# A change to a kernel

A Trainium2 kernel in raw Bass. Each change is traced through the code before it is run; then its result is given, and at the end why.

## The inputs

From the reference program:

~~~python
kernel_name = 'mk_xattn_ffn_d1_seqx_r8_4426e5'
~~~

The reference program's inputs, by name, type and shape:

~~~text
x: float32 [64, 128, 128]
ctx_1024: float32 [64, 120, 128]
mask_BxS2_bf0: bool [64, 120]
L0_xattn_Wq: float32 [128, 128]
L0_xattn_bq: float32 [128]
L0_xattn_Wk: float32 [128, 128]
L0_xattn_bk: float32 [128]
L0_xattn_Wv: float32 [128, 128]
L0_xattn_bv: float32 [128]
L0_xattn_Wo: float32 [128, 128]
L0_xattn_bo: float32 [128]
L0_ffn_Wr: float32 [8, 128]
L0_ffn_W1: float32 [8, 128, 512]
L0_ffn_b1: float32 [8, 512]
L0_ffn_W2: float32 [8, 512, 128]
L0_ffn_b2: float32 [8, 128]
~~~

## The kernel

This version passes the check below. Parts that the changes do not touch are left out, as marked.

~~~python
from contextlib import ExitStack
import concourse.bass as bass
from concourse import mybir
F32 = mybir.dt.float32
F32R = mybir.dt.float32r
U32 = mybir.dt.uint32
I32 = mybir.dt.int32
BF16 = mybir.dt.bfloat16
ALU = mybir.AluOpType
ACT = mybir.ActivationFunctionType
AX = mybir.AxisListType
P = 128
MASKED = -float(2**100)
EPS = 1e-5
class At:
    def __init__(self, quad, phase):
        self.quad, self.phase, self.parity = quad, phase, phase % 2
    def __add__(self, k):
        n = self.phase + k
        return At(self.quad + n // 4 if n // 4 else self.quad, n % 4)
    def count(self, each, more=0):
        return self.quad * (4 * each) + (self.phase * each + more)
    def turns(self, each, more=0):
        return self.quad * each + (each + more)
def moe_attention(nc, x, ctx, mask, maskT, Wq, Wk, bqk, Wv, bv, Wo, bo, Wr, W1, b12, W2, out):
    S, B, D = x.shape
    KL = ctx.shape[2]
    E, _, HID = W1.shape
    H, DH = 16, 8
    G, J = 4, 4
    R = 32
    NHI, NLO, MSK = 3, 7, 11
    NCH = B // 2
    HC = HID // P
    TB = 512
    NTOK = B * S
    TN = TB // P
    NT = (2 * NTOK + E * (TB - 1)) // TB
    REGION = NTOK + TB
    SPARE = E * REGION
    ROW = D + 4
    NOWHERE = 1 << 20
    HEAD = 3
    EARLY = 4
    NQ = B // TN
    SCALE = float(DH) ** -0.5
    N2 = 2 * S
    K2 = 2 * KL
    NK = N2 + K2
    NP = 6
    ND = 4
    NC = 3
    with ExitStack() as st:
        sb = lambda name, shape, dt=F32: st.enter_context(nc.sbuf_tensor(name, shape, dt))
        sem = lambda name: st.enter_context(nc.semaphore(name))
        two = lambda name: [sem(f"{name}{k}") for k in range(2)]
        four = lambda name: [sem(f"{name}{k}") for k in range(4)]
        xres = sb("xres", [P, B, D])
        x2s = sb("x2s", [P, N2])
        xn = [sb(f"xn{k}", [P, 2, D]) for k in range(2)]
        rows = [sb(f"rows{k}", [P, 2, 2, ROW]) for k in range(4)]
        ctxr = [sb(f"ctxr{k}", [P, 2, K2]) for k in range(NC)]
        xT = [sb(f"xT{k}", [P, N2]) for k in range(2)]
        comp = sb("comp", [P, 2 * NK], F32R)
        dense = [sb(f"dense{k}", [P, G, NK], F32R) for k in range(ND)]
        qb = [sb(f"qb{k}", [P, J, G, N2], F32R) for k in range(2)]
        kb = [sb(f"kb{k}", [P, J, G, K2], F32R) for k in range(2)]
        vs_all = [sb(f"vs{k}", [P, 2, H, R]) for k in range(2)]
        vs = [v[0:KL] for v in vs_all]
# ... lines 70 to 106 left out
        taken2 = sb("taken2", [P, E], BF16)
        before = sb("before", [P, E], BF16)
# ... lines 109 to 147 left out
        flat = lambda t, spec: t[:].rearrange(f"{spec} -> p ({spec[2:]})")
        kflat = [flat(kb[k], "p j g n") for k in range(2)]
        qflat = flat(qb[1], "p j g n")
        wtile = [w.rearrange("p (k w n) -> p k w n", k=2, w=2) for w in
# ... lines 152 to 157 left out
        NY = 4
        ybuf = flat(qb[1], "p j g n").bitcast(F32).rearrange("p (k r d) -> p k r d", k=NY, r=2 * TN)
        yin = [ybuf[:, k] for k in range(NY)]
        bank = [st.enter_context(nc.psum_tensor(f"bank{k}", [P, 512], F32)) for k in range(8)]
# ... lines 162 to 168 left out
        w_in, w_in2, wqk_in, bias_in = (sem(k) for k in ("w_in", "w_in2", "wqk_in", "bias_in"))
        dense_set, kb_zero, qb_zero, pad_set = sem("dense_set"), sem("kb_zero"), sem("qb_zero"), sem("pad_set")
        x_in, ctx_in = four("x_in"), [sem(f"ctx_in{k}") for k in range(NC)]
        mask_in, mask_f, mask_dram, mcol_done = sem("mask_in"), sem("mask_f"), sem("mask_dram"), sem("mcol_done")
# ... lines 173 to 176 left out
        tx_full, hx_done, pj_full, hi_done, lo_done, xbo_done = (
            sem(k) for k in ("tx_full", "hx_done", "pj_full", "hi_done", "lo_done", "xbo_done"))
        w_full, w_free = sem("w_full"), sem("w_free")
        dn_in, qblk, kblk, kfirst, mrow = two("dn_in"), two("qblk"), two("kblk"), two("kfirst"), two("mrow")
        v_full, v_taken = sem("v_full"), sem("v_taken")
        nm_full, nm_split = sem("nm_full"), sem("nm_split")
# ... lines 183 to 185 left out
        x2t_full, x2t_taken, rl_full, rl_taken = sem("x2t_full"), sem("x2t_taken"), sem("rl_full"), sem("rl_taken")
        top_max, top_sub, top_exp, pick_chain, share_chain, routed = (
            sem(k) for k in ("top_max", "top_sub", "top_exp", "pick_chain", "share_chain", "routed"))
        pos_full, pos_taken, pos_chain, pos_done, kept = (
            sem(k) for k in ("pos_full", "pos_taken", "pos_chain", "pos_done", "kept"))
# ... lines 191 to 200 left out
        xd = nc.dram_tensor("xd", (SPARE + TB, ROW), F32, kind="Internal").ap()
        yd = nc.dram_tensor("yd", (2 * NTOK, D), F32, kind="Internal").ap()
        wd = nc.dram_tensor("wd", (E, P, 4 * HID), F32R, kind="Internal").ap()
        maskd = nc.dram_tensor("maskd", (B, KL), F32R, kind="Internal").ap()
        out_done = sem("out_done")
        SLOTS = range(-4, NCH + 4)
        XGROUPS = [(0, 1), (1, 2), (2, 4)] + [(a, a + 4) for a in range(4, NCH, 4)]
        XGROUP = {c: i for i, (a, b) in enumerate(XGROUPS) for c in range(a, b)}
        WUNITS = {2 * u: u for u in range(2 * E)}
        def chunk(c):
            return 0 <= c < NCH
        def tiles(eng, body):
            for t in range(-1, 8):
                body(At(t // 4, t % 4), t)
            with eng.Fori(2, NT // 4 - 1) as quad:
                for phase in range(4):
                    body(At(quad, phase), None)
            for t in range(4 * (NT // 4 - 1), NT + 1):
                body(At(t // 4, t % 4), t)
        def alone(eng, semaphore, value):
            if not isinstance(value, int):
                value = eng.to_reg(value)
                eng.wait_ge(ident_done, 2)
            eng.wait_ge(semaphore, value)
        def has(n, ahead):
            return n is None or 0 <= n + ahead < NT
        def after(n, ahead, k):
            return n is None or n + ahead >= k
        block = st.enter_context(nc.Block())
        @block.sync
        def _(sp):
            def load_x(i):
                a, b = XGROUPS[i]
                sp.dma_start(xres[:, 2 * a:2 * b, :], x[:, 2 * a:2 * b, :]).then_inc(x_in[i % 4], 16)
            def load_ctx(p):
                sp.dma_start(ctxr[p % NC][:, :, :], ctx[:, 4 * p:4 * p + 4, :].rearrange("d (c b) k -> d c (b k)", c=2)).then_inc(ctx_in[p % NC], 16)
            def spread_high(c):
                d = dense[c % ND][:]
                if c < ND:
                    sp.wait_ge(dense_set, 2 * (c + 1))
                else:
                    sp.wait_ge(b_full, 8 * (c - ND + 1))
                sp.wait_ge(hi_done, 2 * c + 1)
                sp.dma_start(d[2::4, :, 0:N2].bitcast(F32), comp[:, NK:NK + N2].bitcast(F32)).then_inc(dn_in[c % 2], 16)
                sp.wait_ge(hi_done, 2 * c + 2)
                sp.dma_start(d[2::4, :, N2:NK].bitcast(F32), comp[:, N2:NK].bitcast(F32)).then_inc(dn_in[c % 2], 16)
            def spread_low(c):
                d = dense[c % ND][:]
                sp.wait_ge(lo_done, 2 * c + 1)
                sp.dma_start(d[0::4, :, :].bitcast(F32), comp[:, 0:NK].bitcast(F32)).then_inc(dn_in[c % 2], 16)
                sp.wait_ge(lo_done, 2 * c + 2)
                sp.dma_start(d[1::4, :, :].bitcast(F32), comp[:, NK:2 * NK].bitcast(F32)).then_inc(dn_in[c % 2], 16)
            def mask_rows(c):
                if c == 0:
                    sp.wait_ge(mask_dram, 16)
                sp.wait_ge(kfirst[c % 2], 16 * (c // 2 + 1))
                sp.dma_start(kb[c % 2][MSK:MSK + 1].rearrange("a j g n -> a (j g) n").bitcast(F32),
                             maskd.bitcast(F32)[2 * c:2 * c + 2, :].rearrange("(a g b) k -> a g (b k)", a=1, g=1).to_broadcast([1, G * J, K2])).then_inc(mask_row[c % 2], 16)
            def query_blocks(c):
                if c < 2:
                    sp.wait_ge(qb_zero, c + 1)
                else:
                    sp.wait_ge(b_full, 8 * (c - 1))
                for j in range(J):
                    sp.dma_start(qb[c % 2][R * j:R * j + R, j, :, :].bitcast(F32),
                                 dense[c % ND][R * j:R * j + R, :, 0:N2].bitcast(F32)).then_inc(qblk[c % 2], 16)
            def maxima(c):
                sp.wait_ge(nm_split, 2 * c + 2)
                sp.wait_ge(qblk[c % 2], 64 * (c // 2 + 1))
                for half, row in ((0, NHI), (1, NLO)):
                    sp.dma_start(qb[c % 2][row:row + 1].rearrange("a j g (b q) -> a (j g b) q", b=2).bitcast(F32),
                                 negm[c % 2][:, half, :].bitcast(F32)).then_inc(mrow[c % 2], 16)
# ... lines 273 to 326 left out
            def expert(t):
                return sp.value_load(tab_e[0:1, bass.ds(t.count(1), 1)], min_val=0, max_val=E - 1)
            def load_w1(f, e):
                sp.dma_start(wtile[f.phase][:, :, 0, :].bitcast(F32),
                             wd.bitcast(F32)[bass.ds(e, 1)].rearrange("a p (k w n) -> (a p) k w n", k=2, w=2)[:, :, 0, :]).then_inc(w1_tile[f.phase], 16)
            def load_w2(m, e):
                sp.dma_start(wtile[m.phase][:, :, 1, :].bitcast(F32),
                             wd.bitcast(F32)[bass.ds(e, 1)].rearrange("a p (k w n) -> (a p) k w n", k=2, w=2)[:, :, 1, :]).then_inc(w2_tile[m.phase], 16)
                sp.dma_start(btile[m.phase][:, :], bsb[:, bass.ds(e, 1), :].rearrange("p a c -> p (a c)")).then_inc(b_tile[m.phase], 16)
            def step(t, n):
                def first(m):
                    load_w1(m, expert(m))
                def second(m):
                    load_w2(m, expert(m))
                def load_rows(f):
                    row = sp.value_load(tab_r[0:1, bass.ds(f.count(1), 1)], min_val=0, max_val=SPARE)
                    sp.dma_start(xrow[f.phase][:, :, :],
                                 xd[bass.ds(row, TB), :].rearrange("(p n) w -> p n w", p=P)).then_inc(x_tile[f.phase], 16)
                def routed_to(last):
                    for k in range(4):
                        sp.wait_ge(scat[k], 64 * ((last - k) // 4 + 1))
                if n == -1:
# ... lines 349 to 372 left out
                    load_rows(start[3])
                    return
                for d in (4,):
                    if has(n, d):
# ... lines 377 to 402 left out
            def load_y(k, q):
                sp.dma_start(yin[k], yd.rearrange("(t r) d -> t r d", t=P)[:, bass.ds(q * 2 * TN, 2 * TN), :]).then_inc(y_in[k], 16)
# ... lines 405 to 411 left out
        def _(pool):
# ... lines 413 to 418 left out
            def pads(k):
                g.tensor_copy(dense[k][:, :, 0:N2], ident[:, MSK:MSK + 1].rearrange("p (g a) -> p g a", g=1).to_broadcast([P, G, N2])).then_inc(dense_set, 1)
                g.tensor_copy(dense[k][:, :, N2:NK], ones_k[:, :].rearrange("p (g a) -> p g a", g=1).to_broadcast([P, G, K2])).then_inc(dense_set, 1)
            def set_up():
                for k in range(2):
# ... lines 424 to 444 left out
            def add_bias(c):
                pool.wait_ge(lnx_done, c + 1)
                for b in range(2):
                    xb = xres[:, 2 * c + b:2 * c + b + 1, :]
                    last = g.tensor_tensor(xb, xb, bob[:, :].rearrange("p (a d) -> p a d", a=1), ALU.add)
                last.then_inc(xbo_done, 1)
            def scatter(r, parts):
                if 0 in parts:
                    pool.wait_ge(pos_done, r + 1)
                for bk in parts:
                    g.indirect_dma_start(xd, bass.IndirectOffsetOnAxis(ap=posi[r % 4][:, bk:bk + 1], axis=0),
                                         rows[r % 4][:, bk // 2, bk % 2, :], None,
                                         bounds_check=SPARE - 1, oob_is_err=False).then_inc(scat[r % 4], 16)
# ... lines 458 to 481 left out
            def copy_rows(r):
                pool.wait_ge(ln2_done, r + 1)
                rw = rows[r % 4]
                g.tensor_scalar(rw[:, :, 1, 0:D], rw[:, :, 0, 0:D], 1.0, 0.0, ALU.mult, ALU.add).then_inc(rows2, 1)
                g.tensor_scalar(rw[:, :, :, D:D + 1].bitcast(I32).rearrange("p b k a -> p (b k a)"), idf[:, :], 1.0, 0.0, ALU.mult, ALU.add).then_inc(rows2, 1)
                pool.wait_ge(rows2, 3 * r + 2)
                g.tensor_scalar(idf[:, :], idf[:, :], 1.0, 4.0, ALU.mult, ALU.add).then_inc(rows2, 1)
                pool.wait_ge(rows2, 3 * r + 3)
            def split_weights(u):
                e, w = divmod(u, 2)
                pool.wait_ge(wraw_in[w], 16 * (e + 1))
                if e >= 1:
                    pool.wait_ge(wsave[w], 16 * e)
                g.tensor_scalar(wsp[:, 0, w, :], hid[:, w, :], 1.0, 0.0, ALU.mult, ALU.add).then_inc(wsplit, 1)
                pool.wait_ge(wsplit, 2 * u + 1)
                g.tensor_tensor(wsp[:, 1, w, :], hid[:, w, :], wsp[:, 0, w, :], ALU.subtract).then_inc(wsplit, 1)
            def slot(n):
# ... lines 499 to 519 left out
                if chunk(n - 4):
                    scatter(n - 4, (0, 1) if n < NCH else range(4))
            for n in SLOTS:
                slot(n)
            def keep_places(t, n, d):
                f = t + d
                alone(pool, x_tile[f.phase], f.turns(16))
                if after(n, d, 4):
                    alone(pool, y_out[f.phase], f.turns(64, -64))
                g.tensor_copy(sht[f.phase][:, :], xrow[f.phase][:, :, D + 1])
                g.tensor_copy(idt[f.phase][:, :], xrow[f.phase][:, :, D:D + 1].bitcast(I32).rearrange("p n a -> p (n a)")).then_inc(id_done, 1)
# ... lines 531 to 545 left out
        def _(dve):
            v = nc.vector
            chain = [0]
            def link(ins):
                chain[0] += 1
                ins.then_inc(dve_chain, 1)
                dve.wait_ge(dve_chain, chain[0])
            def put(ins):
                chain[0] += 1
                ins.then_inc(dve_chain, 1)
            def settle():
                dve.wait_ge(dve_chain, chain[0])
            def normalise(w):
                src = small[0][:, :].rearrange("p (h r) -> p h r", h=H)
                dve.wait_ge(ott_full, w + 1)
                v.reciprocal(rden[:].rearrange("p g j -> p (g j)"), src[:, :, DH]).then_inc(rc_done, 1)
                dve.wait_ge(rc_done, w + 1)
                dve.wait_ge(ont_full, w)
                v.tensor_tensor(on[:], src[:, :, 0:DH],
                                rden[:].rearrange("p g (j a) -> p (g j) a", a=1).to_broadcast([P, H, DH]),
                                ALU.mult).then_inc(on_done, 1)
            def residual(w):
                dve.wait_ge(wo_full, w + 1)
                dve.wait_ge(xbo_done, w // 2 + 1)
                xb = xres[:, w:w + 1, :].rearrange("p a d -> p (a d)")
                v.tensor_tensor(xb, small[1][:, 0:D], xb, ALU.add).then_inc(x1_done, 1)
            def low(c):
                dve.wait_ge(hi_done, 2 * c + 2)
                for i, (at, to) in enumerate(((slice(0, N2), 0), (slice(N2, NK), NK + N2))):
                    hi = comp[:, NK:NK + N2] if i == 0 else comp[:, N2:NK]
                    v.scalar_tensor_tensor(comp[:, to:to + at.stop - at.start], narrow[:, at], bias_qk[:, i:i + 1], hi,
                                           ALU.add, ALU.subtract).then_inc(lo_done, 1)
            def best(c, u):
                if not chunk(c):
                    return
                b, gg = divmod(u, G)
                m = 8 * c + u
                dve.wait_ge(w_full, m + 1)
                if u == 0:
                    dve.wait_ge(nm_full, max(c - 1, 0))
                v.tensor_reduce(mx[c % 2][:, :, gg, b], wide[m % 2][:, 0:J * KL].rearrange("p (j k) -> p j k", j=J),
                                op=ALU.max, axis=AX.X).then_inc(w_free, 1)
            def minus_max(c):
                dve.wait_ge(nm_full, c + 1)
                nsrc = small[1][0:J * G * 2, 0:S]
                v.tensor_scalar(negm[c % 2][:, 0, :], nsrc, -1.0, None, ALU.mult).then_inc(nm_split, 1)
                dve.wait_ge(nm_split, 2 * c + 1)
                v.scalar_tensor_tensor(negm[c % 2][:, 1, :], nsrc, -1.0, negm[c % 2][:, 0, :], ALU.mult, ALU.subtract).then_inc(nm_split, 1)
            def todo(n):
                out = []
                if chunk(n + 4):
                    out += [(b, xres[:, 2 * (n + 4) + b:2 * (n + 4) + b + 1, :]) for b in range(2)]
                if chunk(n - 2):
                    out += [(2 + b, xres[:, 2 * (n - 2) + b:2 * (n - 2) + b + 1, :]) for b in range(2)]
                return out
            def moments(n):
                i = n + 4
                if not todo(n):
                    return
                if chunk(n + 4):
                    k = XGROUP[n + 4]
                    dve.wait_ge(x_in[k % 4], 16 * (k // 4 + 1))
                if chunk(n - 2):
                    dve.wait_ge(x1_done, 2 * (n - 2) + 2)
                if i:
                    dve.wait_ge(ag_done, i)
                for b, src in todo(n):
                    last = v.bn_stats(stats[:, b, :], src.rearrange("p a d -> p (a d)"))
                last.then_inc(st_done, 1)
            def gather(n):
                i = n + 4
                if not todo(n):
                    return
                dve.wait_ge(st_done, i + 1)
                if i:
                    dve.wait_ge(nt_done, i)
                for b, _ in todo(n):
                    last = v.bn_aggr(mv[:, b, :], stats[:, b, :])
                last.then_inc(ag_done, 1)
            def route(r, k):
                if not chunk(r):
                    return
                if k == 0:
                    dve.wait_ge(rl_taken, r + 1)
                    v.tensor_copy(pick[:, :].rearrange("p (b k) -> p b k", b=2), tidx[:, :, 0:2]).then_inc(pick_chain, 1)
                elif k == 1:
                    dve.wait_ge(pick_chain, 4 * r + 1)
                    if r:
                        dve.wait_ge(pos_done, r)
                    v.tensor_tensor(hot[:].rearrange("p b k e -> p (b k) e"), pick[:, :].rearrange("p (k a) -> p k a", a=1).to_broadcast([P, 4, E]),
                                    eidx[:].rearrange("p (a e) -> p a e", a=1).to_broadcast([P, 4, E]), ALU.is_equal).then_inc(pick_chain, 1)
                elif k == 2:
                    dve.wait_ge(pick_chain, 4 * r + 2)
                    if r:
                        dve.wait_ge(pos_chain, 3 * r)
                    v.tensor_tensor(taken[:], hot[:, :, 0, :], hot[:, :, 1, :], ALU.add).then_inc(pick_chain, 1)
                elif k == 3:
                    dve.wait_ge(pick_chain, 4 * r + 3)
                    v.tensor_tensor(taken2[:, :], taken[:, 0, :], taken[:, 1, :], ALU.add).then_inc(pick_chain, 1)
                elif k == 4:
                    dve.wait_ge(top_exp, r + 1)
                    v.tensor_reduce(tsum[:, :], tope[:], op=ALU.add, axis=AX.X).then_inc(share_chain, 1)
                elif k == 5:
                    dve.wait_ge(share_chain, 2 * r + 1)
                    v.reciprocal(tinv[:, :], tsum[:, :]).then_inc(share_chain, 1)
                else:
                    dve.wait_ge(share_chain, 2 * r + 2)
                    dve.wait_ge(ln2_done, r + 1)
                    v.tensor_tensor(rows[r % 4][:, :, :, D + 1], tope[:, :, 0:2],
                                    tinv[:].rearrange("p (b a) -> p b a", a=1).to_broadcast([P, 2, 2]),
                                    ALU.mult).then_inc(routed, 1)
            def position(r, k):
                if not chunk(r):
                    return
                if k == 0:
                    dve.wait_ge(pos_full, r + 1)
                    v.tensor_tensor(place[:], narrow[:, pos_at].rearrange("p (b e) -> p b e", b=2),
                                    region[:].rearrange("p (a e) -> p a e", a=1).to_broadcast([P, 2, E]), ALU.add).then_inc(pos_taken, 1)
                    if r == NCH - EARLY:
                        dve.wait_ge(early_full, 1)
                    v.tensor_tensor(before[:, :], before[:, :], taken2[:, :], ALU.add).then_inc(pos_chain, 1)
                elif k == 1:
                    dve.wait_ge(pos_taken, r + 1)
                    for b in range(2):
                        last = v.tensor_tensor(placed[:, 2 * b:2 * b + 2, :], hot[:, b, :, :],
                                               place[:, b:b + 1, :].to_broadcast([P, 2, E]), ALU.mult)
                    last.then_inc(pos_chain, 1)
                elif k == 2:
                    dve.wait_ge(pos_chain, 3 * r + 2)
                    v.tensor_reduce(posf[:, :], placed[:], op=ALU.add, axis=AX.X).then_inc(pos_chain, 1)
                else:
                    dve.wait_ge(pos_chain, 3 * r + 3)
                    if r >= 4:
                        dve.wait_ge(scat[r % 4], 64 * (r // 4))
                    v.tensor_copy(posi[r % 4][:, :], posf[:, :]).then_inc(pos_done, 1)
            def choose(r):
                dve.wait_ge(rl_full, r + 1)
                lg = narrow[:, rl_at].rearrange("p (b e) -> p b e", b=2)
                for b in range(2):
                    last = v.max(top[:, b, :], lg[:, b, :])
                last.then_inc(top_max, 1)
                dve.wait_ge(top_max, r + 1)
                for b in range(2):
                    last = v.max_index(tidx[:, b, :], top[:, b, :], lg[:, b, :])
                last.then_inc(rl_taken, 1)
                v.tensor_tensor(topd[:], top[:], top[:, :, 0:1].to_broadcast([P, 2, E]), ALU.subtract).then_inc(top_sub, 1)
            def early_lead():
                dve.wait_ge(early_full, 1)
                counts = wide[0][0:1, 0:E]
                link(v.max(most[:, :], counts))
                link(v.max_index(most_i[:, :], most[:, :], counts))
                link(v.tensor_copy(lead[:, :], most_i[:, 0:1]))
                put(v.tensor_copy(tab_e[:, 0:HEAD], lead[:, 0:1].to_broadcast([1, HEAD])))
                v.scalar_tensor_tensor(tab_r[:, 0:HEAD], lead[:, 0:1].to_broadcast([1, HEAD]), float(REGION), lead_ofs[:, :],
                                       ALU.mult, ALU.add).then_inc(led, 1)
                link(v.tensor_scalar(lead_at[:, 0:E], eidx[0:1, :], lead[:, 0:1], None, ALU.is_equal))
                put(v.tensor_scalar(lead_row[:, :], lead_at[:, 0:1], float(HEAD * TB), None, ALU.mult))
                put(v.tensor_tensor(lead_step[:, :], lead_at[:, 1:E + 1], lead_at[:, 0:E], ALU.subtract))
                settle()
            def slot(n):
                if chunk(n - 1):
                    normalise(2 * n - 2)
                if chunk(n - 2):
                    residual(2 * n - 3)
                route(n - 4, 0)
                best(n + 1, 4)
                route(n - 4, 1)
                best(n + 1, 5)
                route(n - 4, 2)
                moments(n)
                route(n - 4, 3)
                gather(n)
                position(n - 4, 0)
                best(n + 1, 6)
                best(n + 1, 7)
                position(n - 4, 1)
                route(n - 4, 4)
                if chunk(n - 1):
                    normalise(2 * n - 1)
                if chunk(n + 1):
                    minus_max(n + 1)
                if chunk(n + 3):
                    low(n + 3)
                route(n - 4, 5)
                best(n + 2, 0)
                position(n - 4, 2)
                route(n - 4, 6)
                best(n + 2, 1)
                position(n - 4, 3)
                if chunk(n - 1):
                    residual(2 * n - 2)
                best(n + 2, 2)
                best(n + 2, 3)
                if chunk(n - 3):
                    choose(n - 3)
                if n - 4 == NCH - 1 - EARLY:
                    early_lead()
            dve.wait_ge(ident_done, 2)
            v.tensor_tensor(ones_k[:, :], ident[:, NHI:NHI + 1], ident[:, NLO:NLO + 1], ALU.add).then_inc(pad_set, 1)
            put(v.memset(mv[:], 1.0))
            put(v.memset(lead_at[:], 0.0))
            link(v.memset(stats[:], 1.0))
            v.memset(flat(kb[0], "p j g n").bitcast(F32), 0.0).then_inc(kb_zero, 1)
            def masks():
                dve.wait_ge(mask_in, 32)
                put(v.tensor_copy(maskg[:, :], masku[:, :]))
                put(v.tensor_copy(mcol[:, :], maskuT[:, :]))
                settle()
                v.tensor_scalar(maskf[:, :], maskg[:, :], MASKED, None, ALU.mult).then_inc(mask_f, 1)
                v.tensor_scalar(mcol[:, :], mcol[:, :], MASKED * SCALE, None, ALU.mult).then_inc(mcol_done, 1)
            def router_weights():
                dve.wait_ge(kept, 13)
                put(v.tensor_copy(tri[:, :], trif[:, :]))
                put(v.memset(ones[:, :], 1.0))
                put(v.memset(before[:, :], 0.0))
            def output_bias():
                dve.wait_ge(w_in2, 32)
                dve.wait_ge(bo_done, 1)
                v.tensor_tensor(bob[:, :], heads[:, 0:D], bob[:, :], ALU.add).then_inc(bo_done, 1)
            def lower_x(t):
                dve.wait_ge(xt_hi, t.count(1, 1))
                v.tensor_tensor(xTl[t.parity], bank[4][:, :], xTh[t.parity], ALU.subtract).then_inc(xt_lo, 1)
            for n in SLOTS:
# ... lines 769 to 771 left out
                if n == -3:
                    v.memset(flat(kb[1], "p j g n").bitcast(F32), 0.0).then_inc(kb_zero, 1)
                if n == -2:
                    router_weights()
# ... lines 776 to 794 left out
            def lower(t, c):
                dve.wait_ge(h_val, t.count(HC, c + 1))
                v.tensor_tensor(hhl[:, 1, c, :], hid[:, c % 2, :], hhl[:, 0, c, :], ALU.subtract).then_inc(h_lo, 1)
# ... lines 798 to 818 left out
            def combine(k, it):
                q = it * NY + k
                dve.wait_ge(y_in[k], it * 16 + 16)
                for i, done in enumerate((fin_a, fin_b)):
                    if i:
                        dve.wait_ge(fin_a, q + 1)
                    xb = xres[:, bass.ds(q * TN, TN), :]
                    v.tensor_tensor(xb, yin[k].rearrange("p (b i) d -> p b i d", i=2)[:, :, i, :], xb, ALU.add).then_inc(done, 1)
            with dve.Fori(0, NQ // NY) as it:
                for k in range(NY):
                    combine(k, it)
        @block.scalar
        def _(act):
            a = nc.scalar
            def clear(blocks):
                a.activation(flat(blocks, "p j g n"), ident[:, P - 1:P].to_broadcast([P, J * G * N2]), ACT.Copy, scale=0.0).then_inc(qb_zero, 1)
            for k, w in ((0, Wq), (1, Wk)):
                act.dma_start(wraw[:, k, :], w).then_inc(wqk_in, 16)
            act.wait_ge(ident_done, 2)
            clear(qb[0])
            def exponential(c, t):
                if not chunk(c):
                    return
                i = 8 * c + t
                act.wait_ge(b_full, i + 1)
                if i >= NP:
                    act.wait_ge(pv_done, (i - NP) // 4 + 1)
                if i == 0:
                    act.wait_ge(mcol_done, 1)
                a.activation(pt[i % NP][:].rearrange("p j q -> p (j q)"), scores[t % 2][0:KL, :], ACT.Exp,
                             bias=mcol[:, 2 * c + t // G:2 * c + t // G + 1], scale=SCALE).then_inc(exp_done, 1)
            def take_x(f):
                act.wait_ge(tx_full, f + 1)
                a.activation(xT[f % 2][:, :], small[1][:, 0:N2], ACT.Copy).then_inc(hx_done, 1)
            def high(c):
                act.wait_ge(pj_full, c + 1)
                if c == 0:
                    act.wait_ge(bias_in, 16)
                else:
                    act.wait_ge(dn_in[(c - 1) % 2], 64 * ((c - 1) // 2 + 1))
                a.activation(comp[:, NK:NK + N2], narrow[:, 0:N2], ACT.Identity, bias=bias_qk[:, 0:1]).then_inc(hi_done, 1)
                a.activation(comp[:, N2:NK], narrow[:, N2:NK], ACT.Identity, bias=bias_qk[:, 1:2]).then_inc(hi_done, 1)
            def take_values(c):
                act.wait_ge(v_full, c + 1)
                if c == 0:
                    act.wait_ge(vs_zero, 4)
                if c >= 2:
                    act.wait_ge(pv_done, 2 * (c - 1))
                a.activation(vs[c % 2][:, :, :, 0:DH].rearrange("p b h d -> p (b h) d"),
                             small[0][0:KL, 0:2 * D].rearrange("p (b h d) -> p (b h) d", b=2, h=H), ACT.Copy).then_inc(v_taken, 1)
            def take_heads(w):
                act.wait_ge(pv_done, w + 1)
                if w >= 2:
                    act.wait_ge(ott_full, w - 1)
                a.activation(ots[w % 2][:].rearrange("p g q -> p (g q)"), heads[:, :], ACT.Copy).then_inc(ot_taken, 1)
            def take_on(w):
                act.wait_ge(ont_full, w + 1)
                if w:
                    act.wait_ge(wo_full, w)
                a.activation(onT[:, :], small[1][:, 0:S], ACT.Copy).then_inc(ont_taken, 1)
            def norm_x(n):
                f = n + 4
                act.wait_ge(nt_done, f + 1)
                if f >= 2:
                    act.wait_ge(tx_full, f - 1)
                for b in range(2):
                    last = a.activation(xn[f % 2][:, b, :], xres[:, 2 * f + b, :], ACT.Identity,
                                        bias=shift[:, b:b + 1], scale=ys[1][:, b:b + 1])
                last.then_inc(lnx_done, 1)
            def norm_rows(n):
                r = n - 2
                act.wait_ge(nt_done, n + 5)
                if r >= 4:
                    act.wait_ge(scat[r % 4], 64 * (r // 4))
                for b in range(2):
                    last = a.activation(rows[r % 4][:, b, 0, 0:D], xres[:, 2 * r + b, :], ACT.Identity,
                                        bias=shift[:, 2 + b:3 + b], scale=ys[1][:, 2 + b:3 + b])
                last.then_inc(ln2_done, 1)
            def top_exps(r):
                act.wait_ge(top_sub, r + 1)
                a.activation(tope[:].rearrange("p b e -> p (b e)"), topd[:].rearrange("p b e -> p (b e)"), ACT.Exp).then_inc(top_exp, 1)
            def key_blocks(c):
                if c < 2:
                    act.wait_ge(kb_zero, c + 1)
                else:
                    act.wait_ge(w_full, 8 * (c - 1))
                act.wait_ge(dn_in[c % 2], 64 * (c // 2 + 1))
                for j in range(J):
                    act.dma_start(kb[c % 2][R * j:R * j + R, j, :, :].bitcast(F32),
                                 dense[c % ND][R * j:R * j + R, :, N2:NK].bitcast(F32)).then_inc((kblk if j else kfirst)[c % 2], 16)
            def take_rows(r):
                act.wait_ge(x2t_full, r + 1)
                if r:
                    act.wait_ge(rl_full, r)
                a.activation(x2s[:, :], small[0][:, 0:N2], ACT.Copy).then_inc(x2t_taken, 1)
            def slot(n):
                exponential(n, 0)
                if chunk(n - 4):
                    top_exps(n - 4)
                exponential(n, 1)
                if chunk(n + 2):
                    key_blocks(n + 2)
                if chunk(n - 1):
                    take_heads(2 * n - 1)
                if chunk(n - 3):
                    take_rows(n - 3)
                if chunk(n + 3):
                    take_x(n + 3)
                exponential(n, 2)
                exponential(n, 3)
                if chunk(n - 1):
                    take_on(2 * n - 2)
                if chunk(n + 3):
                    high(n + 3)
                exponential(n, 4)
                exponential(n, 5)
                if chunk(n):
                    take_heads(2 * n)
                if chunk(n + 1):
                    take_values(n + 1)
                if chunk(n + 4):
                    norm_x(n)
                exponential(n, 6)
                if chunk(n - 1):
                    take_on(2 * n - 1)
                exponential(n, 7)
                if chunk(n - 2):
                    norm_rows(n)
            def upper_x(t, n, d):
                f = t + d
                act.wait_ge(xt_full, f.count(1, 1))
                if after(n, d, 2):
                    act.wait_ge(h_full, f.count(HC, -HC))
                a.activation(xTh[f.parity], bank[4][:, :], ACT.Copy).then_inc(xt_hi, 1)
            for n in SLOTS:
                slot(n)
                if n == -2:
                    clear(qb[1])
            upper_x(At(-1, 3), -1, 1)
            a.activation(warm[:, :], ident[0:1, 0:1], ACT.Gelu)
            def step(t, n):
                f = t + 1
                for c in range(HC):
                    if has(n, 1):
                        if c == 0:
                            act.wait_ge(b_tile[f.phase], f.turns(16))
                        bias = btile[f.phase][:, c:c + 1]
                        act.wait_ge(h_full, f.count(HC, c + 1))
                        a.activation(hhl[:, 0, c, :], bank[c][:, :], ACT.Gelu, bias=bias).then_inc(h_hi, 1)
                        if c >= 2 or n != -1:
                            act.wait_ge(h_lo, f.count(HC, c - 1))
                        a.activation(hid[:, c % 2, :], bank[c][:, :], ACT.Gelu, bias=bias).then_inc(h_val, 1)
                    if c == 1 and has(n, 2):
                        upper_x(t, n, 2)
            tiles(act, step)
            with act.Fori(0, NQ) as q:
                act.wait_ge(fin_b, q + 1)
                act.dma_start(out[:, bass.ds(q * TN, TN), :],
                              xres[:, bass.ds(q * TN, TN), :]).then_inc(out_done, 16)
            act.wait_ge(out_done, 16 * NQ)
        @block.tensor
        def _(pe):
            t_ = nc.tensor
            pe.wait_ge(ident_done, 2)
            def output_bias():
                pe.wait_ge(w_in, 2 * 16)
                pe.wait_ge(w_in2, 32)
                t_.matmul(heads[:, 0:D], bvT[:, :], wraw[:, 3, :], start=True, stop=True).then_inc(bo_done, 1)
            def turn_chunk(f):
                n = f - 3
                pe.wait_ge(lnx_done, f + 1)
                pe.wait_ge(hx_done, f)
                if chunk(n - 2):
                    pe.wait_ge(x1_done, 2 * n - 2)
                elif chunk(n):
                    pe.wait_ge(nm_split, 2 * n + 2)
                for b in range(2):
                    last = t_.transpose(small[1][:, b * S:(b + 1) * S], xn[f % 2][:, b, :], ident[:, :])
                last.then_inc(tx_full, 1)
            def project(c):
                pe.wait_ge(hx_done, c + 1)
                if c == 0:
                    pe.wait_ge(wqk_in, 32)
                else:
                    pe.wait_ge(lo_done, 2 * c)
                if c >= 7:
                    pe.wait_ge(pos_taken, c - 6)
                p = c // 2
                pe.wait_ge(ctx_in[p % NC], 16 * (p // NC + 1))
                t_.matmul(narrow[:, 0:N2], wraw[:, 0, :], xT[c % 2][:, :], start=True, stop=True)
                t_.matmul(narrow[:, N2:NK], wraw[:, 1, :], ctxr[p % NC][:, c % 2, :], start=True, stop=True).then_inc(pj_full, 1)
            def values(c):
                if c >= 2:
                    pe.wait_ge(on_done, 2 * (c - 1))
                elif c == 1:
                    pe.wait_ge(v_taken, 1)
                else:
                    pe.wait_ge(w_in, 2 * 16)
                for b in range(2):
                    last = t_.matmul(small[0][0:KL, b * D:(b + 1) * D],
                                     ctxr[(c // 2) % NC][:, c % 2, b * KL:(b + 1) * KL], wraw[:, 2, :], start=True, stop=True)
                last.then_inc(v_full, 1)
            def turn_heads(w):
                c, b = divmod(w, 2)
                pe.wait_ge(ot_taken, w + 1)
                if b == 0 and chunk(c + 1):
                    pe.wait_ge(v_taken, c + 2)
                elif b and chunk(c - 2):
                    pe.wait_ge(x2t_taken, c - 1)
                else:
                    pe.wait_ge(on_done, w)
                for g in range(G):
                    last = t_.transpose(small[0][:, g * P:(g + 1) * P], ots[w % 2][:, g, :], ident[:, :])
                last.then_inc(ott_full, 1)
            def turn_on(w):
                c, b = divmod(w, 2)
                pe.wait_ge(on_done, w + 1)
                if b:
                    pe.wait_ge(x1_done, w)
                elif chunk(c + 4):
                    pe.wait_ge(hx_done, c + 5)
                else:
                    pe.wait_ge(x1_done, w)
                t_.transpose(small[1][:, 0:S], on[:].rearrange("p h d -> p (h d)"), ident[:, :]).then_inc(ont_full, 1)
            def project_out(w):
                c, b = divmod(w, 2)
                pe.wait_ge(ont_taken, w + 1)
                if b == 0 and chunk(c + 2):
                    pe.wait_ge(nm_split, 2 * (c + 2) + 2)
                t_.matmul(small[1][:, 0:D], onT[:, :], wraw[:, 3, :], start=True, stop=True).then_inc(wo_full, 1)
            def by_query(c, u):
                if not chunk(c):
                    return
                b, g = divmod(u, G)
                if u == 0:
                    pe.wait_ge(kblk[c % 2], 48 * (c // 2 + 1))
                    pe.wait_ge(mask_row[c % 2], 16 * (c // 2 + 1))
                m = 8 * c + u
                if m >= 2:
                    pe.wait_ge(w_free, m - 1)
                t_.matmul(wide[m % 2][:, 0:J * KL].rearrange("p (j k) -> p j k", j=J), dense[c % ND][:, g, b * S:(b + 1) * S],
                          kb[c % 2][:, :, g, b * KL:(b + 1) * KL], start=True, stop=True).then_inc(w_full, 1)
            def by_key(c, t):
                if not chunk(c):
                    return
                b, g = divmod(t, G)
                i = 8 * c + t
                if t == 0:
                    pe.wait_ge(mrow[c % 2], 32 * (c // 2 + 1))
                if i >= 2:
                    pe.wait_ge(exp_done, i - 1)
                t_.matmul(scores[t % 2][0:KL, :].rearrange("p (j q) -> p j q", j=J), dense[c % ND][:, g, N2 + b * KL:N2 + (b + 1) * KL],
                          qb[c % 2][:, :, g, b * S:(b + 1) * S], start=True, stop=True).then_inc(b_full, 1)
            def weigh(w):
                c, b = divmod(w, 2)
                pe.wait_ge(exp_done, 4 * w + 4)
                if w == 0:
                    pe.wait_ge(bo_done, 2)
                else:
                    pe.wait_ge(ot_taken, w)
                if b == 0:
                    pe.wait_ge(v_taken, c + 1)
                for g in range(G):
                    for j in range(J):
                        last = t_.matmul(heads[R * j:R * j + R, g * S:(g + 1) * S], vs[c % 2][:, b, G * g + j, :],
                                         pt[(4 * w + g) % NP][:, j, :], start=True, stop=True, tile_position=(0, R * j))
                last.then_inc(pv_done, 1)
            def turn_maxima(c):
                pe.wait_ge(w_free, 8 * c + 8)
                if chunk(c - 2):
                    pe.wait_ge(ont_taken, 2 * (c - 2) + 1)
                else:
                    pe.wait_ge(hx_done, c + 3)
                t_.transpose(small[1][0:J * G * 2, 0:S], mx[c % 2][:].rearrange("p j g b -> p (j g b)"), ident[:, :]).then_inc(nm_full, 1)
            def turn_rows(r):
                pe.wait_ge(ln2_done, r + 1)
                pe.wait_ge(on_done, min(2 * (r + 2) + 1, 2 * NCH))
                if r:
                    pe.wait_ge(x2t_taken, r)
                for b in range(2):
                    last = t_.transpose(small[0][:, b * S:(b + 1) * S], rows[r % 4][:, b, 0, 0:D], ident[:, :])
                last.then_inc(x2t_full, 1)
            def logits(r):
                pe.wait_ge(x2t_taken, r + 1)
                if chunk(r + 6):
                    pe.wait_ge(lo_done, 2 * (r + 6) + 2)
                if r:
                    pe.wait_ge(pos_taken, r)
                if r == 0:
                    pe.wait_ge(w_in, 3 * 16)
                for b in range(2):
                    last = t_.matmul(narrow[:, rl_at.start + b * E:rl_at.start + (b + 1) * E], x2s[:, b * S:(b + 1) * S],
                                     wrT[:, :], start=True, stop=True)
                last.then_inc(rl_full, 1)
            def earlier(r):
                pe.wait_ge(pick_chain, 4 * r + 4)
                pe.wait_ge(rl_taken, r + 1)
                for b in range(2):
                    dst = narrow[:, pos_at.start + b * E:pos_at.start + (b + 1) * E]
                    t_.matmul(dst, tri[:, :], taken[:, b, :], start=True, stop=False)
                    last = t_.matmul(dst, ones[:, :], before[:, :], start=False, stop=b == 0)
                    if b:
                        last = t_.matmul(dst, ones[:, :], taken[:, 0, :], start=False, stop=True)
                last.then_inc(pos_full, 1)
            def slot(n):
                by_key(n, 0)
                by_key(n, 1)
                if chunk(n - 2):
                    project_out(2 * n - 3)
                by_query(n + 1, 4)
                by_query(n + 1, 5)
                if chunk(n - 1):
                    weigh(2 * n - 1)
                if n == -1:
                    output_bias()
                if chunk(n - 3):
                    turn_rows(n - 3)
                if chunk(n + 3):
                    turn_chunk(n + 3)
                if chunk(n - 4):
                    earlier(n - 4)
                by_key(n, 2)
                by_key(n, 3)
                by_query(n + 1, 6)
                by_query(n + 1, 7)
                if chunk(n - 1):
                    turn_on(2 * n - 2)
                if chunk(n + 3):
                    project(n + 3)
                if chunk(n - 1):
                    turn_heads(2 * n - 1)
                by_key(n, 4)
                by_key(n, 5)
                if chunk(n + 1):
                    turn_maxima(n + 1)
                by_query(n + 2, 0)
                by_query(n + 2, 1)
                if chunk(n):
                    weigh(2 * n)
                if chunk(n - 1):
                    project_out(2 * n - 2)
                if chunk(n + 1):
                    values(n + 1)
                by_key(n, 6)
                by_key(n, 7)
                by_query(n + 2, 2)
                by_query(n + 2, 3)
                if chunk(n - 1):
                    turn_on(2 * n - 1)
                if chunk(n - 3):
                    logits(n - 3)
                if chunk(n):
                    turn_heads(2 * n)
                if n - 4 == NCH - 1 - EARLY:
                    pe.wait_ge(pos_chain, 3 * (n - 4) + 1)
                    t_.matmul(wide[0][:, 0:E], ones[:, :], before[:, :], start=True, stop=True).then_inc(early_full, 1)
            def turn_x(t, n, d):
                f = t + d
                pe.wait_ge(x_tile[f.phase], f.turns(16))
                if not (n == -1 and d == 1):
                    pe.wait_ge(xt_lo, f.count(1))
                for j in range(TN):
                    last = t_.transpose(bank[4][:, j * P:(j + 1) * P], xrow[f.phase][:, j, 0:D], ident[:, :])
                last.then_inc(xt_full, 1)
            for n in SLOTS:
                slot(n)
            pe.wait_ge(pos_chain, 3 * NCH - 2)
            pe.wait_ge(x2t_taken, NCH)
            t_.matmul(small[0][:, 0:E], ones[:, :], before[:, :], start=True, stop=True).then_inc(cnt_full, 1)
            turn_x(At(-1, 3), -1, 1)
            def step(t, n):
                for c in range(HC):
                    cs = slice(c * P, (c + 1) * P)
                    if has(n, 0):
                        w, y = wtile[t.phase], ysum[t.parity]
                        if c == 0:
# ... lines 1195 to 1217 left out
                    if c == 2 and has(n, -1):
                        p = t + -1
                        pe.wait_ge(yt_taken, p.count(1, 1))
                        if n == 1:
                            pe.wait_ge(tables, 2)
                        else:
                            pe.wait_ge(yr_taken, p.count(1))
                        for j in range(TN):
# ... lines 1226 to 1228 left out
def laid_out(inputs):
    import numpy as np
    a = {name: np.asarray(value) for name, value in inputs.items()}
    E, HID, D = a['L0_ffn_W2'].shape
    b1 = a['L0_ffn_b1'].reshape(E, HID // P, P).transpose(2, 0, 1)
    cols = np.arange(D).reshape(4, 4, 8).transpose(1, 2, 0).reshape(D)
    b2 = a['L0_ffn_b2'].T.reshape(D, E, 1)
    return {
        'x': a['x'].transpose(1, 0, 2),
        'ctx': a['ctx_1024'].transpose(2, 0, 1),
# ... lines 1239 to 1247 left out
def kernel(**inputs):
# ... lines 1249 to 1254 left out
    for name, value in laid_out(inputs).items():
        a = _np.ascontiguousarray(value)
        arrays[f"in_{name}"] = a
        args.append(nc.dram_tensor(f"in_{name}", a.shape, _mybir.dt.from_np(a.dtype), kind="ExternalInput").ap())
    B, S, D = inputs["x"].shape
    out = nc.dram_tensor("out_0", (S, B, D), F32, kind="ExternalOutput").ap()
    moe_attention(nc, *args, out)
    r = _run(nc, [arrays], core_ids=[0])
    return _np.ascontiguousarray(r.results[0]["out_0"].transpose(1, 0, 2))
~~~

## The check

Each version is built for the chip and then run in the instruction-level simulator with its race detector on. The run must end, and the outputs must be finite and agree with the reference within bounds. A version can fail by a data race, a semaphore race, a deadlock, NaN or inf, wrong values, a read of memory that it has not written, or a refusal by the build. The simulator fills memory that was never written with NaN and refuses most reads of bytes that still belong to an earlier tile.

## Change 1, to the kernel above

~~~diff
--- before.py
+++ after.py
@@ -897,15 +897,17 @@
             def top_exps(r):
                 act.wait_ge(top_sub, r + 1)
                 a.activation(tope[:].rearrange("p b e -> p (b e)"), topd[:].rearrange("p b e -> p (b e)"), ACT.Exp).then_inc(top_exp, 1)
-            def key_blocks(c):
-                if c < 2:
-                    act.wait_ge(kb_zero, c + 1)
-                else:
-                    act.wait_ge(w_full, 8 * (c - 1))
-                act.wait_ge(dn_in[c % 2], 64 * (c // 2 + 1))
-                for j in range(J):
-                    act.dma_start(kb[c % 2][R * j:R * j + R, j, :, :].bitcast(F32),
-                                 dense[c % ND][R * j:R * j + R, :, N2:NK].bitcast(F32)).then_inc((kblk if j else kfirst)[c % 2], 16)
+            def key_block(c, j):
+                if not chunk(c):
+                    return
+                if j == 0:
+                    if c < 2:
+                        act.wait_ge(kb_zero, c + 1)
+                    else:
+                        act.wait_ge(w_full, 8 * (c - 1))
+                    act.wait_ge(dn_in[c % 2], 64 * (c // 2 + 1))
+                act.dma_start(kb[c % 2][R * j:R * j + R, j, :, :].bitcast(F32),
+                             dense[c % ND][R * j:R * j + R, :, N2:NK].bitcast(F32)).then_inc((kblk if j else kfirst)[c % 2], 16)
             def take_rows(r):
                 act.wait_ge(x2t_full, r + 1)
                 if r:
@@ -916,15 +918,17 @@
                 if chunk(n - 4):
                     top_exps(n - 4)
                 exponential(n, 1)
-                if chunk(n + 2):
-                    key_blocks(n + 2)
+                key_block(n + 2, 0)
                 if chunk(n - 1):
                     take_heads(2 * n - 1)
+                key_block(n + 2, 1)
                 if chunk(n - 3):
                     take_rows(n - 3)
                 if chunk(n + 3):
                     take_x(n + 3)
+                key_block(n + 2, 2)
                 exponential(n, 2)
+                key_block(n + 2, 3)
                 exponential(n, 3)
                 if chunk(n - 1):
                     take_on(2 * n - 2)
@@ -1111,7 +1115,7 @@
                                      wrT[:, :], start=True, stop=True)
                 last.then_inc(rl_full, 1)
             def earlier(r):
-                pe.wait_ge(pick_chain, 4 * r + 4)
+                pe.wait_ge(pick_chain, 4 * r + 3)
                 pe.wait_ge(rl_taken, r + 1)
                 for b in range(2):
                     dst = narrow[:, pos_at.start + b * E:pos_at.start + (b + 1) * E]
~~~

### Trace

1. The diff, hunk by hunk.
 - Hunk 1: `key_blocks(c)` becomes `key_block(c, j)`, one DMA per call. The three waits (`kb_zero`, `w_full`, `dn_in`) now sit under `if j == 0`. It touches `kb`, `dense`, `kfirst` and `kblk`.
 - Hunk 2: the four calls spread over the scalar queue's slot: after `exponential(n, 1)`, after `take_heads(2 * n - 1)`, after `take_x(n + 3)`, and after `exponential(n, 2)`.
 - Hunk 3: in `earlier(r)` on the tensor queue, `pick_chain, 4 * r + 4` becomes `4 * r + 3`. It touches `taken`, `taken2`, `before`, `narrow` and `pos_full`.

2. Key blocks, waits and addresses. For c = 0 (n = -2), j = 0 waits `kb_zero` ≥ 1 and `dn_in[0]` ≥ 64; for c = 5, it waits `w_full` ≥ 32 and `dn_in[1]` ≥ 192. Calls j = 1..3 come later on the same in-order issuing sequencer, so they issue after those waits have passed. Source `dense[c % ND][R*j:R*j+R, :, N2:NK]` and destination `kb[c % 2][R*j:R*j+R, j, :, :]` are textually the old ones. The guard `if not chunk(c): return` replaces the caller's `if chunk(n + 2)`; n = -4 and -3 give c = -2 and -1, and both are skipped.

3. Key blocks, counts. `kfirst` gets 16 from j = 0 and `kblk` gets 48 from j = 1..3, per c. `by_query` waits `48 * (c // 2 + 1)`, the full total for that parity, so no partial completion can satisfy it. The next use of the same parity is c + 2, whose j = 0 waits `w_full` ≥ 8(c + 1). That requires `by_query(c, 7)`, which follows the completed 48. Increments of two generations therefore do not mix.

4. Key blocks, reuse of the source. Could a delayed j = 3 read `dense[c % ND]` while chunk c + 4 overwrites it? `spread_high(c + 4)` waits `b_full` ≥ 8(c + 1), that is `by_key(c, 7)`. On the tensor queue `by_query(c, u)` stands ahead of `by_key(c, 7)`, and `by_query(c, 0)` has waited for all the `kblk` counts. `kfirst` is covered through `mask_rows(c)`, which waits for it before raising `mask_row`, also awaited by `by_query(c, 0)`. The source is protected.

5. Key blocks, deadlock. Call j = 3 for c = n + 2 now follows `exponential(n, 2)`, which needs `by_key(n, 2)`. Its consumer `by_query(n + 2, 0)` comes in tensor slot n after `by_key(n, 5)`. Before `by_key(n, 2)` the tensor queue has `by_query(n + 1, 4)` and `(n + 1, 5)`, fed by blocks of c = n + 1 from scalar slot n - 1, and `earlier(n - 4)`, which needs vector work ahead of `best(n + 1, 6)`. `take_rows(n - 3)` and `take_x(n + 3)` need `turn_rows` and `turn_chunk`, both ahead of `earlier`. Nothing in that stretch needs blocks of n + 2, so no cycle appears. The sync queue's slot order is left out, but `kfirst` still comes at its old place.

6. The lowered wait, direct reads by `earlier`. Increments of `pick_chain` per r: `pick` gives 4r+1, `hot` 4r+2, `taken` 4r+3, `taken2` 4r+4. `earlier` reads `taken`, `ones`, `tri` and `before`, never `taken2`. At 4r+3 `taken` has been written. Is `before` ready from r - 1? `route(r, 2)` waits `pos_chain` ≥ 3r, which includes the `before` update of `position(r - 1, 0)`, and only then writes `taken`. For r = 3: `pos_chain` ≥ 9, then `pick_chain` 15. The matmul operands are ordered.

7. The lowered wait, what it carried to others. `position(r, 0)` on the vector engine has `dve.wait_ge(pos_full, r + 1)` and then `v.tensor_tensor(before[:, :], before[:, :], taken2[:, :], ALU.add)`. `taken2` is written by `route(r, 3)` on that same engine. Which wait orders this read after that write? Before the change: write of `taken2` → `pick_chain` 4r+4 → `earlier(r)` → `pos_full` r+1 → `position(r, 0)`. No vector-queue line waits on 4r+4: `route(r + 1, 1)` waits `4 * (r + 1) + 1`, later, and `route(r, 3)` itself waits only 4r+3.

8. By hand, r = 0 (n = 4). Vector order: `route(0, 2)` raises `pick_chain` to 3; `moments(4)`; `route(0, 3)` waits for 3 and issues the `taken2` write; `gather(4)`; `position(0, 0)`. With the change, the tensor queue may run `earlier(0)` at `pick_chain` = 3 and raise `pos_full` to 1 while the `taken2` write is still unissued or in flight. `position(0, 0)` then passes its wait at once. Does `gather(4)` supply an order? It waits `st_done` ≥ 9, raised by `moments(4)`, which is issued ahead of `route(0, 3)`, and `nt_done` ≥ 8, which rests on the previous gather. Neither comes after the `taken2` write. On the vector queue `ag_done` from this gather is awaited only in the next slot's `moments`.

9. Could another wait on the tensor queue ahead of `earlier(r)` imply it? `by_query(n + 1, 5)` waits `w_free` for `best(n + 1, 3)`, from the previous slot. `weigh` and `turn_rows` rest on `ot_taken` and on `on_done` 2n - 1, which is `normalise(2n - 2)` at slot start. `turn_chunk(n + 3)` waits `lnx_done` n + 4, resting on `gather(n - 1)`. `rl_taken` r + 1 is from `choose`, the previous slot. All precede `route(r, 3)`.

10. Is queue order on the vector engine enough by itself? The Trainium skill's VectorE page states that the drain between operations does not make a same-engine read-after-write safe, and that it needs a semaphore. It also reports that an intervening operation removed staleness in a measurement; here two `bn_aggr` groups and the `place` add may intervene, so values would probably come out right. That is timing and not an ordering edge. In the last slots `todo(n)` is empty (n - 2 ≥ NCH), so `gather` is absent and only the `place` add lies between. The code elsewhere waits for same-engine producers, for example `dve.wait_ge(pos_chain, 3 * r + 2)` ahead of the reduction of `placed`.

11. Reverse hazard: `route(r + 1, 3)` overwrites `taken2` after `route(r + 1, 2)` has waited `pos_chain` ≥ 3(r + 1), which follows the `before` update. That side holds.

12. Weighing. The DMA split is ordered and live. The lowered threshold leaves the read of `taken2` in `position(r, 0)` unordered with its write in `route(r, 3)`, from r = 0 on every schedule. Wrong routing positions could follow only with stale data, so an unordered access on SBUF is forecast to be reported first.

Verdict before the run: it fails with a data race (chance of passing: 7 in 100).

### Result

The version failed with a data race.

~~~text
RaceCondition: Single-core race (core 0)
READ(taken2) without proper synchronization with prior op WRITE(taken2) which is DVE instruction #157, but this READ is only synchronized with DVE instructions through #156.
Prior Instruction I-4277 : DVE TensorTensor wait:S[pick_chain]>=3 out=[dt.bfloat16@taken2_set:[[8, 128], [1, 8]]] in=[dt.bfloat16@taken_set:[[16, 128], [1, 8]], dt.bfloat16@taken_set+8:[[16, 128], [1, 8]]] op=AluOpType.add  update:S[pick_chain]++1
Current Instruction I-4286 : DVE TensorTensor out=[dt.bfloat16@before_set:[[8, 128], [1, 8]]] in=[dt.bfloat16@before_set:[[8, 128], [1, 8]], dt.bfloat16@taken2_set:[[8, 128], [1, 8]]] op=AluOpType.add  update:S[pos_chain]++1
~~~

## Trying a fix

Step 7 of the trace found this fault. The message's WRITE, I-4277, waiting `pick_chain` >= 3, is `route(0, 3)`, and its READ, I-4286, is the `before` add of `position(0, 0)`. Restoring `4 * r + 4` in `earlier` supplies the missing edge; the key-block split stays.

~~~diff
--- before.py
+++ after.py
@@ -1116,5 +1116,5 @@
                 last.then_inc(rl_full, 1)
             def earlier(r):
-                pe.wait_ge(pick_chain, 4 * r + 3)
+                pe.wait_ge(pick_chain, 4 * r + 4)
                 pe.wait_ge(rl_taken, r + 1)
                 for b in range(2):
~~~

With 4r+4 awaited, `pos_full` r+1 follows the completed `taken2` write, so the add in `position(r, 0)` is ordered behind it, as in the passing version. No new wait or count enters. The remaining risk is the split of the key blocks, whose counts, source reuse and queue order hold by steps 2 to 5; a second fault hidden there by the early stop is unlikely. Chance of passing: 93 in 100.

The patched version passed the check.

The run confirms in the simulator that the restored `4 * r + 4` removes the race and that the `key_block` split passes with it; the patched version was not run on a chip. The patch cures the fault. It gives up the change's third hunk: `earlier(r)` waits again for `taken2`, which it never reads. A wait for `pick_chain` 4r+4 in `position(r, 0)`, ahead of the `before` add, would by the printed lines order the same read and keep that overlap.

## Why change 1 failed

The deciding rule is that queue order on the Vector engine does not order a read after a write (the Trainium skill's VectorE page); a wait or an explicit drain must. Before the change the order came by way of the tensor queue, through `earlier` and `pos_full`.

Harm on a chip is not run. The `place` add always intervenes here, and the page's measured staleness concerned consecutive operations: an observation, not a guarantee.

The trace in hindsight. Steps 7 to 9 decided it and hold: 7 named the lost chain, 8 ruled out `gather(4)`, and 9 excluded the other waits on the tensor queue.

The patched version settles, within the simulator, that the spread-out `key_block` calls neither deadlock nor race, as steps 2 to 5 held. It does not test `earlier` at 4r+3, whose operands step 6 found ordered. Step 5 left the sync queue's omitted slot order open. Step 10's view that values would probably come out right is not run.

To carry over. When a wait threshold is lowered because the waiting instruction does not need the last increment, check whether that wait also carried, through the semaphore it leads to, an order between two other instructions, including a write and a later read on the same Vector queue.
